# A change to a kernel

A Trainium2 kernel in Tile for eight cores. Each change is traced through the code before it is run; then its result is given, and at the end why.

## The inputs

From the reference program:

~~~python
kernel_name = 'mk_seq_postln_d1_jaxref_r4_5de41b'
~~~

The reference program's inputs, by name, type and shape, before any split over the cores:

~~~text
L0_attn_embedded: bfloat16 [8, 512, 256]
L0_attn_Wq: bfloat16 [256, 256]
L0_attn_bq: bfloat16 [256]
L0_attn_Wk: bfloat16 [256, 256]
L0_attn_bk: bfloat16 [256]
L0_attn_Wv: bfloat16 [256, 256]
L0_attn_bv: bfloat16 [256]
L0_attn_gamma: bfloat16 [256]
L0_attn_beta: bfloat16 [256]
L0_ffn_w1_w: bfloat16 [1024, 256]
L0_ffn_w1_s: bfloat16 [1024]
L0_ffn_w2_w: bfloat16 [1024, 256]
L0_ffn_w2_s: bfloat16 [1024]
L0_ffn_h1_w: bfloat16 [1024, 1024]
L0_ffn_h1_s: bfloat16 [1024]
L0_ffn_h2_w: bfloat16 [1024, 1024]
L0_ffn_h2_s: bfloat16 [1024]
L0_ffn_w3_w: bfloat16 [256, 1024]
L0_ffn_w3_s: bfloat16 [256]
~~~

## The kernel

This version passes the check below.

~~~python
import concourse.bass as bass
from concourse import mybir
from concourse.masks import make_identity
BF = mybir.dt.bfloat16
F32 = mybir.dt.float32
ACT = mybir.ActivationFunctionType
ALU = mybir.AluOpType
AX = mybir.AxisListType
def input_shard_spec():
    return {"L0_attn_embedded": (("core_a", "core_b", "hbm"), None, None)}
def kernel(tc, ins, outs):
    nc = tc.nc
    out = outs[0]
    x_d = ins["L0_attn_embedded"][0]
    SC = 1.0 / float(512.0 ** 0.5)
    EPS = 1e-5
    from contextlib import ExitStack
    with ExitStack() as es:
        cp = es.enter_context(tc.sbuf_pool(name="consts", bufs=1))
        wp = es.enter_context(tc.sbuf_pool(name="weights", bufs=1))
        ap_ = es.enter_context(tc.sbuf_pool(name="acts", bufs=1))
        pp = es.enter_context(tc.sbuf_pool(name="probs", bufs=4))
        tp = es.enter_context(tc.sbuf_pool(name="tmp", bufs=2))
        ps_s = es.enter_context(tc.psum_pool(name="ps_s", bufs=3))
        ps_t = es.enter_context(tc.psum_pool(name="ps_t", bufs=3))
        ps_a = es.enter_context(tc.psum_pool(name="ps_a", bufs=1))
        ps_m = es.enter_context(tc.psum_pool(name="ps_m", bufs=1))
        ET = mybir.EngineType
        es.enter_context(tc.manual_schedule(engines={ET.PE, ET.Activation, ET.DVE, ET.Pool, ET.SP}))
        wz = cp.tile([128, 512], BF, name="wz")
        nc.vector.memset(wz[:], 0.0)
        def warm(n=1):
            wm = ps_m.tile([128, 256], F32, name="mm")
            for _ in range(n):
                nc.tensor.matmul(wm[:], wz[:, 0:128], wz[:, 0:256], start=True, stop=True)
        warm(18)
        wqP = wp.tile([128, 2, 16, 32], BF, name="wqP")
        wkP = wp.tile([128, 2, 16, 32], BF, name="wkP")
        nc.gpsimd.memset(wqP[:], 0.0)
        nc.vector.memset(wkP[:], 0.0)
        def wload(name, d, rows, cols):
            t = wp.tile([128, cols // 128, rows], BF, name=name)
            nc.sync.dma_start_transpose(out=t[:], in_=d)
            return t
        xT = wload("xT", x_d, 512, 256)
        wqT = wload("wqT", ins["L0_attn_Wq"][:, :], 256, 256)
        wkT = wload("wkT", ins["L0_attn_Wk"][:, :], 256, 256)
        wvT = wload("wvT", ins["L0_attn_Wv"][:, :], 256, 256)
        w1T = wload("w1T", ins["L0_ffn_w1_w"][:, :], 1024, 256)
        w2T = wload("w2T", ins["L0_ffn_w2_w"][:, :], 1024, 256)
        h1T = wload("h1T", ins["L0_ffn_h1_w"][:, :], 1024, 1024)
        h2T = wload("h2T", ins["L0_ffn_h2_w"][:, :], 1024, 1024)
        w3T = wload("w3T", ins["L0_ffn_w3_w"][:, :], 256, 1024)
        brow = cp.tile([1, 2, 16, 32], BF, name="brow")
        nc.vector.memset(brow[:], 0.0)
        nc.vector.memset(brow[:, 1, :, 16:17], 1.0)
        nc.scalar.dma_start(out=brow[:, 0, :, 0:16], in_=ins["L0_attn_bq"][:].rearrange("(o h d) -> o h d", o=1, d=16))
        nc.scalar.dma_start(out=brow[:, 1, :, 0:16], in_=ins["L0_attn_bk"][:].rearrange("(o h d) -> o h d", o=1, d=16))
        bvb = cp.tile([128, 256], BF, name="bvb")
        nc.scalar.dma_start(out=bvb[:], in_=ins["L0_attn_bv"][:].partition_broadcast(128))
        x_sb = ap_.tile([128, 4, 256], BF, name="x_sb")
        scr = cp.tile([16, 128], BF, name="scr")
        s1r = cp.tile([128, 1024], BF, name="s1r")
        s2r = cp.tile([128, 1024], BF, name="s2r")
        gam = cp.tile([128, 256], BF, name="gam")
        bet = cp.tile([128, 256], BF, name="bet")
        w3s = cp.tile([128, 256], BF, name="w3s")
        ident = cp.tile([128, 128], BF, name="ident")
        make_identity(nc, ident[:])
        one1 = cp.tile([1, 1], BF, name="one1")
        nc.vector.memset(one1[:], 1.0)
        mps = [cp.tile([128, 4, 32], BF, name="mpad%d" % i) for i in range(4)]
        for m_ in mps:
            nc.vector.memset(m_[:], 0.0)
        vone = cp.tile([128, 32], BF, name="vone")
        nc.vector.memset(vone[:], 0.0)
        nc.vector.memset(vone[:, 16:17], 1.0)
        mhalf = cp.tile([128, 1], F32, name="mhalf")
        nc.vector.memset(mhalf[:], -0.5)
        def padw(P_, T_, eng):
            o, i = P_[:, :, :, 0:16], T_[:].rearrange("p a (h d) -> p a h d", d=16)
            if eng is nc.scalar:
                eng.copy(o, i)
            else:
                eng.tensor_copy(o, i)
        bps = ps_m.tile([128, 8], F32, name="mm")
        for j in range(2):
            for g in range(4):
                nc.tensor.matmul(bps[:, 4 * j + g:4 * j + g + 1],
                                 brow[:, j, 4 * g:4 * g + 4, :].rearrange("p h d -> p (h d)"), one1[:],
                                 start=True, stop=True)
        bcol = cp.tile([128, 8], F32, name="bcol")
        nc.vector.tensor_copy(bcol[:], bps[:])
        scol = cp.tile([128, 16], F32, name="scol")
        def mk_scol():
            sps = ps_m.tile([128, 16], BF, name="mm")
            nc.tensor.transpose(sps[:], scr[:], ident[0:16, 0:16])
            nc.vector.tensor_copy(scol[:], sps[:])
        qT = ap_.tile([128, 4, 512], BF, name="qT")
        kT = ap_.tile([128, 4, 512], BF, name="kT")
        qA = ap_.tile([128, 4, 512], BF, name="qA")
        vF = ap_.tile([128, 4, 16, 32], BF, name="vF")
        vZ = ap_.tile([128, 4, 16, 32], BF, name="vZ")
        nc.gpsimd.memset(vF[:], 0.0)
        nc.gpsimd.memset(vF[:, :, :, 16:17], 1.0)
        nc.gpsimd.memset(vZ[:], 0.0)
        nc.gpsimd.dma_start(out=x_sb[:], in_=x_d.rearrange("(t p) c -> p t c", p=128))
        nc.gpsimd.dma_start(out=s1r[:], in_=ins["L0_ffn_w1_s"][:].partition_broadcast(128))
        nc.gpsimd.dma_start(out=s2r[:], in_=ins["L0_ffn_w2_s"][:].partition_broadcast(128))
        for i, n in enumerate(["h1_s", "h2_s"]):
            nc.gpsimd.dma_start(out=scr[8 * i:8 * i + 8, :], in_=ins["L0_ffn_" + n][:].rearrange("(a b) -> a b", b=128))
        nc.gpsimd.dma_start(out=gam[:], in_=ins["L0_attn_gamma"][:].partition_broadcast(128))
        nc.gpsimd.dma_start(out=bet[:], in_=ins["L0_attn_beta"][:].partition_broadcast(128))
        nc.gpsimd.dma_start(out=w3s[:], in_=ins["L0_ffn_w3_s"][:].partition_broadcast(128))
        def proj_qk(dst, wP, j, g, pool, nm, eng):
            p = pool.tile([128, 512], F32, name=nm)
            for a in range(2):
                nc.tensor.matmul(p[:], wP[:, a, 4 * g:4 * g + 4, :].rearrange("p h d -> p (h d)"), xT[:, a, :],
                                 start=(a == 0), stop=(a == 1))
            bias = bcol[:, 4 * j + g:4 * j + g + 1]
            if eng is nc.scalar:
                nc.scalar.activation(dst[:, g, :], p[:], ACT.Identity, bias=bias)
            else:
                nc.vector.tensor_scalar(out=dst[:, g, :], in0=p[:], scalar1=bias, scalar2=None, op0=ALU.add)
        def proj_half(dst, wP, j, g, f):
            c = slice(256 * f, 256 * f + 256)
            p = ps_t.tile([128, 256], F32, name="st")
            for a in range(2):
                nc.tensor.matmul(p[:], wP[:, a, 4 * g:4 * g + 4, :].rearrange("p h d -> p (h d)"), xT[:, a, c],
                                 start=(a == 0), stop=(a == 1))
            nc.scalar.activation(dst[:, g, c], p[:], ACT.Identity, bias=bcol[:, 4 * j + g:4 * j + g + 1])
        def proj_v(kt):
            p = ps_t.tile([128, 256], F32, name="st")
            for a in range(2):
                nc.tensor.matmul(p[:], xT[:, a, kt * 128:(kt + 1) * 128], wvT[:, a, :], start=(a == 0), stop=(a == 1))
            vr = tp.tile([128, 256], BF, name="vr")
            nc.scalar.copy(vr[:], p[:])
            h = lambda t: t.rearrange("p (h d) -> p h d", d=16)
            nc.gpsimd.tensor_tensor(out=vZ[:, kt, :, 0:16], in0=h(vr[:]), in1=h(bvb[:]), op=ALU.add)
            nc.gpsimd.tensor_copy(vF[:, kt, :, 0:16], vZ[:, kt, :, 0:16])
        def s_head(u, hh):
            g, qt = divmod(u, 4)
            r = slice(32 * hh, 32 * hh + 32)
            s = ps_s.tile([128, 512], F32, name="s")
            nc.tensor.matmul(s[:], qT[r, g, qt * 128:(qt + 1) * 128], kT[r, g, :], start=True, stop=True)
            nc.vector.tensor_reduce(out=mps[u % 4][:, hh, 16:17], in_=s[:], axis=AX.X, op=ALU.max, negate=True)
        def q_part(u):
            g, qt = divmod(u, 4)
            c = slice(qt * 128, qt * 128 + 128)
            p = ps_m.tile([128, 128], F32, name="mm")
            nc.tensor.matmul(p[:], mps[u % 4][:].rearrange("p h d -> p (h d)"), ident[:], start=True, stop=False)
            nc.tensor.matmul(p[:], ident[:], qT[:, g, c], start=False, stop=True)
            nc.scalar.copy(qA[:, g, c], p[:])
        avs = [None] * 4
        Ps = {}
        def t_head(u, hh):
            g, qt = divmod(u, 4)
            c = slice(qt * 128, qt * 128 + 128)
            if hh == 0:
                Ps[u] = pp.tile([128, 4, 4, 128], BF, name="P")
            r = slice(32 * hh, 32 * hh + 32)
            st = ps_t.tile([128, 4, 128], F32, name="st")
            for kt in range(4):
                nc.tensor.matmul(st[:, kt, :], kT[r, g, kt * 128:(kt + 1) * 128], qA[r, g, c], start=True, stop=True)
            nc.scalar.activation(Ps[u][:, hh], st[:], ACT.Exp, scale=SC)
        def quad(si, u, hs):
            tiles = []
            for i in si:
                uu, hh = divmod(i, 4)
                g, qt = divmod(uu, 4)
                r = slice(32 * hh, 32 * hh + 32)
                s_ = ps_s.tile([128, 512], F32, name="s")
                nc.tensor.matmul(s_[:], qT[r, g, qt * 128:(qt + 1) * 128], kT[r, g, :], start=True, stop=True)
                tiles.append((uu, hh, s_))
            if hs:
                g, qt = divmod(u, 4)
                c = slice(qt * 128, qt * 128 + 128)
                if hs[0] == 0:
                    Ps[u] = pp.tile([128, 4, 4, 128], BF, name="P")
                late = not si and hs[0] == 2
                sts = [(ps_s if late else ps_t).tile([128, 4, 128], F32, name="s" if late else "st") for _ in hs]
                for kt in range(4):
                    for hh, st in zip(hs, sts):
                        r = slice(32 * hh, 32 * hh + 32)
                        nc.tensor.matmul(st[:, kt, :], kT[r, g, kt * 128:(kt + 1) * 128], qA[r, g, c], start=True, stop=True)
                for hh, st in zip(hs, sts):
                    nc.scalar.activation(Ps[u][:, hh], st[:], ACT.Exp, scale=SC)
            for uu, hh, s_ in tiles:
                nc.vector.tensor_reduce(out=mps[uu % 4][:, hh, 16:17], in_=s_[:], axis=AX.X, op=ALU.max, negate=True)
        Pms = {}
        def mask(u):
            g, qt = divmod(u, 4)
            Pms[u] = pp.tile([128, 4, 128], BF, name="Pm")
            nc.gpsimd.affine_select(out=Pms[u][:], in_=Ps[u][:, :, qt, :], pattern=[[0, 4], [-1, 128]],
                                    compare_op=ALU.is_ge, fill=0.0, base=0, channel_multiplier=1)
        def av_part(u):
            g, qt = divmod(u, 4)
            if qt == 0:
                avs[g] = ps_a.tile([128, 512], F32, name="av")
            av = avs[g]
            c = slice(qt * 128, qt * 128 + 128)
            P, Pm = Ps.pop(u), Pms.pop(u)
            mms = [(kt, "F" if kt > qt else "1", False) for kt in range(4)] + [(qt, "Z", True)]
            for n, (kt, w, masked) in enumerate(mms):
                for hh in range(4):
                    r = slice(32 * hh, 32 * hh + 32)
                    W = vone[:] if w == "1" else (vF if w == "F" else vZ)[:, kt, 4 * g + hh, :]
                    nc.tensor.matmul(av[r, c], W, Pm[:, hh, :] if masked else P[:, hh, kt, :],
                                     start=(n == 0), stop=(n == 4), skip_group_check=True)
        x1 = ap_.tile([128, 4, 256], BF, name="x1")
        x1T = ap_.tile([128, 2, 512], BF, name="x1T")
        xb = ap_.tile([128, 4, 256], F32, name="xb")
        def stats(src):
            st6 = tp.tile([128, 6], F32, name="st6")
            mv = tp.tile([128, 2], F32, name="mv")
            rs = tp.tile([128, 1], F32, name="rs")
            nc.vector.bn_stats(st6[:], src)
            nc.vector.bn_aggr(mv[:], st6[:])
            nc.vector.tensor_scalar(out=rs[:], in0=mv[:, 1:2], scalar1=EPS, scalar2=None, op0=ALU.add)
            nc.gpsimd.tensor_tensor(out=rs[:], in0=rs[:], in1=mhalf[:], op=ALU.pow)
            return mv, rs
        def z_steps(g):
            fast = g > 0
            T = {}
            def tr():
                T["zt"] = tp.tile([128, 16, 32], F32, name="zt")
                nc.vector.transpose(out=T["zt"][:], in_=avs[g][:].rearrange("p (t j) -> p j t", j=16))
            def rec():
                T["rd"] = tp.tile([128, 16, 1], F32, name="rd")
                nc.vector.reciprocal(T["rd"][:], T["zt"][:, :, 16:17])
            eng = nc.vector if fast else nc.gpsimd
            def mul():
                T["y"] = tp.tile([128, 16, 16], F32, name="y")
                eng.tensor_tensor(out=T["y"][:], in0=T["zt"][:, :, 0:16], in1=T["rd"][:].to_broadcast([128, 16, 16]), op=ALU.mult)
                T["yf"] = T["y"][:].rearrange("p j d -> p (j d)")
            def add():
                eng.tensor_tensor(out=T["yf"], in0=T["yf"], in1=x_sb[:, g, :], op=ALU.add)
            def mkstats(key, nm):
                def bn():
                    T["st6"] = tp.tile([128, 6], F32, name="st6")
                    nc.vector.bn_stats(T["st6"][:], T[key])
                def agg():
                    T["mv"] = tp.tile([128, 2], F32, name="mv")
                    nc.vector.bn_aggr(T["mv"][:], T["st6"][:])
                def rs():
                    T["rs"] = tp.tile([128, 1], F32, name="rs")
                    nc.vector.tensor_scalar(out=T["rs"][:], in0=T["mv"][:, 1:2], scalar1=EPS, scalar2=None, op0=ALU.add)
                    nc.gpsimd.tensor_tensor(out=T["rs"][:], in0=T["rs"][:], in1=mhalf[:], op=ALU.pow)
                def nmr():
                    T["nm"] = tp.tile([128, 1], F32, name="nm")
                    nc.vector.scalar_tensor_tensor(out=T["nm"][:], in0=T["mv"][:, 0:1], scalar=-1.0, in1=T["rs"][:],
                                                   op0=ALU.mult, op1=ALU.mult)
                return [bn, agg, rs] + ([nmr] if nm else [])
            def yn():
                T["yn"] = tp.tile([128, 256], F32, name="yn")
                T["ynf"] = T["yn"][:]
            def n1f():
                yn()
                nc.vector.scalar_tensor_tensor(out=T["ynf"], in0=T["yf"], scalar=T["mv"][:, 0:1], in1=gam[:],
                                               op0=ALU.subtract, op1=ALU.mult)
            def n2f():
                nc.vector.scalar_tensor_tensor(out=T["ynf"], in0=T["ynf"], scalar=T["rs"][:], in1=xb[:, g, :],
                                               op0=ALU.mult, op1=ALU.add)
            def n3f():
                nc.vector.tensor_scalar(out=x1[:, g, :], in0=T["ynf"], scalar1=T["mv"][:, 0:1], scalar2=T["rs"][:],
                                        op0=ALU.subtract, op1=ALU.mult)
            def n1s():
                yn()
                nc.scalar.activation(T["ynf"], T["yf"], ACT.Identity, bias=T["nm"][:], scale=T["rs"][:])
            def n2s():
                nc.gpsimd.tensor_tensor(out=T["ynf"], in0=T["ynf"], in1=gam[:], op=ALU.mult)
                nc.gpsimd.tensor_tensor(out=T["ynf"], in0=T["ynf"], in1=xb[:, g, :], op=ALU.add)
            def n3s():
                nc.scalar.activation(x1[:, g, :], T["ynf"], ACT.Identity, bias=T["nm"][:], scale=T["rs"][:])
            def pt():
                T["p"] = ps_m.tile([128, 2, 128], BF, name="mm")
                for a in range(2):
                    nc.tensor.transpose(T["p"][:, a, :], x1[:, g, a * 128:(a + 1) * 128], ident[:])
            def cp_():
                nc.scalar.copy(x1T[:, :, g * 128:(g + 1) * 128], T["p"][:])
            def nop():
                pass
            N = [nop]
            if fast:
                return ([tr, rec, mul, add] + mkstats("yf", False) + N + [n1f, n2f] + mkstats("ynf", False) + N * 2
                        + [n3f] + N * 3 + [pt, cp_])
            return ([tr, rec, mul, add] + N * 2 + mkstats("yf", True)[:3] + N + mkstats("yf", True)[3:] + N + [n1s, n2s] + N * 2
                    + mkstats("ynf", True)[:3] + N + mkstats("ynf", True)[3:] + N + [n3s] + N + [pt, cp_])
        hA = ap_.tile([128, 8, 512], BF, name="hA")
        hB = ap_.tile([128, 8, 512], BF, name="hB")
        mine = ap_.tile([128, 4, 256], BF, name="mine")
        w1S = wp.tile([128, 2, 1024], BF, name="w1S")
        w2S = wp.tile([128, 2, 1024], BF, name="w2S")
        def l1(tk, ots, pool, nm):
            w = tk.stop - tk.start
            n = len(ots)
            T = {}
            def mm():
                T["ab"] = pool.tile([128, 2, n, w], F32, name=nm)
                for j, W in enumerate((w1S, w2S)):
                    for i, ot in enumerate(ots):
                        for a in range(2):
                            nc.tensor.matmul(T["ab"][:, j, i, :], W[:, a, ot * 128:ot * 128 + 128], x1T[:, a, tk],
                                             start=(a == 0), stop=(a == 1))
            def act():
                T["t"] = tp.tile([128, n, w], F32, name="si", bufs=3)
                nc.scalar.activation(T["t"][:], T["ab"][:, 0], ACT.Tanh, scale=0.5)
            def dve():
                T["u"] = tp.tile([128, n, w], F32, name="su", bufs=3)
                nc.vector.scalar_tensor_tensor(out=T["u"][:], in0=T["t"][:], scalar=1.0, in1=T["ab"][:, 0],
                                               op0=ALU.add, op1=ALU.mult)
            def pool_():
                nc.vector.scalar_tensor_tensor(out=hA[:, ots[0]:ots[0] + n, tk], in0=T["ab"][:, 1], scalar=0.5, in1=T["u"][:],
                                               op0=ALU.mult, op1=ALU.mult)
            return [mm, act, dve, pool_]
        def l1e(tk, ots, pool, nm):
            n, w = len(ots), tk.stop - tk.start
            T = {}
            def mm():
                T["ab"] = pool.tile([128, 2, n, w], F32, name=nm)
                for j, W in enumerate((w1S, w2S)):
                    for i, ot in enumerate(ots):
                        for a in range(2):
                            nc.tensor.matmul(T["ab"][:, j, i, :], W[:, a, ot * 128:ot * 128 + 128], x1T[:, a, tk],
                                             start=(a == 0), stop=(a == 1))
            def ev():
                T["c"] = tp.tile([128, 2, n, w], BF, name="eab", bufs=2)
                nc.scalar.copy(T["c"][:], T["ab"][:])
            def act():
                T["t"] = tp.tile([128, n, w], BF, name="et", bufs=2)
                nc.scalar.activation(T["t"][:], T["c"][:, 0], ACT.Tanh, scale=0.5)
            def pool_():
                T["u"] = tp.tile([128, n, w], BF, name="eu", bufs=2)
                nc.gpsimd.tensor_scalar(out=T["u"][:], in0=T["t"][:], scalar1=0.5, scalar2=0.5, op0=ALU.mult, op1=ALU.add)
                nc.gpsimd.tensor_tensor(out=T["u"][:], in0=T["u"][:], in1=T["c"][:, 0], op=ALU.mult)
            def dve():
                nc.vector.tensor_tensor(out=hA[:, ots[0]:ots[0] + n, tk], in0=T["c"][:, 1], in1=T["u"][:], op=ALU.mult)
            return [mm, ev, act, pool_, dve]
        def hid(f, src, W, dst, so, o2):
            tk = slice(f * 256, f * 256 + 256)
            p = ps_t.tile([128, 2, 256], F32, name="st")
            for i in range(2):
                ot = 2 * o2 + i
                for k in range(8):
                    nc.tensor.matmul(p[:, i, :], W[:, k, ot * 128:ot * 128 + 128], src[:, k, tk], start=(k == 0), stop=(k == 7))
            for i in range(2):
                ot = 2 * o2 + i
                nc.scalar.activation(dst[:, ot, tk], p[:, i, :], ACT.Gelu, scale=scol[:, so + ot:so + ot + 1])
        hP = ap_.tile([128, 8, 256], BF, name="hP")
        def hid_pre(g, q):
            p = ps_t.tile([128, 2, 128], F32, name="st")
            for i in range(2):
                for k in range(8):
                    nc.tensor.matmul(p[:, i, :], h1T[:, k, (2 * q + i) * 128:(2 * q + i) * 128 + 128],
                                     hA[:, k, 128 * g:128 * g + 128], start=(k == 0), stop=(k == 7))
            nc.vector.tensor_copy(hP[:, 2 * q:2 * q + 2, 128 * g:128 * g + 128], p[:])
        def hid_g(g, q, pool, nm):
            tk = slice(128 * g, 128 * g + 128)
            p = pool.tile([128, 2, 128], F32, name=nm)
            for i in range(2):
                for k in range(8):
                    nc.tensor.matmul(p[:, i, :], h2T[:, k, (2 * q + i) * 128:(2 * q + i) * 128 + 128],
                                     hB[:, k, tk], start=(k == 0), stop=(k == 7))
            for i in range(2):
                ot = 2 * q + i
                nc.scalar.activation(hA[:, ot, tk], p[:, i, :], ACT.Gelu, scale=scol[:, 8 + ot:9 + ot])
        def gelu_pre(q):
            for ot in (2 * q, 2 * q + 1):
                nc.scalar.activation(hB[:, ot, 0:256], hP[:, ot, :], ACT.Gelu, scale=scol[:, ot:ot + 1])
        w3S = wp.tile([128, 8, 256], BF, name="w3S")
        def w3_mm(o, g, ks):
            if ks[0] == 0:
                nc.tensor.matmul(o[:], ident[:], x1[:, g, :], start=True, stop=False)
            for k in ks:
                nc.tensor.matmul(o[:], hA[:, k, g * 128:g * 128 + 128], w3S[:, k, :], start=False, stop=(k == 7))
        def w3_fin(os_, gs):
            st6 = [tp.tile([128, 6], F32, name="st6") for _ in gs]
            mv = [tp.tile([128, 2], F32, name="mv") for _ in gs]
            rs = [tp.tile([128, 1], F32, name="rs") for _ in gs]
            R = range(len(gs))
            for i in R:
                nc.vector.bn_stats(st6[i][:], os_[i][:])
            for i in R:
                nc.vector.bn_aggr(mv[i][:], st6[i][:])
            for i in R:
                nc.vector.tensor_scalar(out=rs[i][:], in0=mv[i][:, 1:2], scalar1=EPS, scalar2=None, op0=ALU.add)
            for i in R:
                nc.gpsimd.tensor_tensor(out=rs[i][:], in0=rs[i][:], in1=mhalf[:], op=ALU.pow)
            for i in R:
                nc.vector.tensor_scalar(out=mine[:, gs[i], :], in0=os_[i][:], scalar1=mv[i][:, 0:1], scalar2=rs[i][:],
                                        op0=ALU.subtract, op1=ALU.mult)
        every = ap_.tile([128, 8, 4, 256], BF, name="every")
        def send(g0, n):
            dst = every[:, :, g0:g0 + n, :]
            with tc.collective(replica_groups=[list(range(8))], shared_outs=[dst], sems=1) as cc:
                (recv,) = cc.sems
                cc.remote_dma_broadcast_einops(dst.rearrange("p r t c -> p r (t c)"),
                                               mine[:, g0:g0 + n, :].rearrange("p t c -> p (t c)"),
                                               remote_sem=recv, repeat="R p f -> S p R f")
                cc.wait_inc(recv, 16, acquire=[dst])
            for g in range(g0, g0 + n):
                nc.sync.dma_start(out=out[:, 128 * g:128 * g + 128, :].rearrange("r p c -> p r c"), in_=every[:, :, g, :])
        padw(wqP, wqT, nc.vector)
        padw(wkP, wkT, nc.vector)
        proj_qk(qT, wqP, 0, 0, ps_s, "s", nc.scalar)
        p0 = ps_t.tile([128, 512], F32, name="st")
        for a in range(2):
            nc.tensor.matmul(p0[:], wkP[:, a, 0:4, :].rearrange("p h d -> p (h d)"), xT[:, a, :], start=(a == 0), stop=(a == 1))
        nc.vector.tensor_scalar(out=kT[:, 0, 0:256], in0=p0[:, 0:256], scalar1=bcol[:, 4:5], scalar2=None, op0=ALU.add)
        nc.scalar.activation(kT[:, 0, 256:512], p0[:, 256:512], ACT.Identity, bias=bcol[:, 4:5])
        for hh in range(4):
            s_head(0, hh)
        proj_v(0)
        for hh in range(4):
            s_head(1, hh)
            if hh == 1:
                q_part(0)
                proj_v(1)
        s_head(2, 0)
        s_head(2, 1)
        later = [[] for _ in range(64 + 40)]
        for i, kt in ((0, 2), (2, 3)):
            later[i].append(lambda kt=kt: proj_v(kt))
        for i, g, d in ((1, 1, 1), (10, 2, 3), (24, 3, 3)):
            for n in range(4):
                dst, wP, j, f = (kT, wkP, 1, n) if n < 2 else (qT, wqP, 0, n - 2)
                later[i + d * n].append(lambda dst=dst, wP=wP, j=j, g=g, f=f: proj_half(dst, wP, j, g, f))
        later[22].append(mk_scol)
        for q in range(16):
            j, a, hf = q // 8, (q // 4) % 2, q % 4
            later[8 + 2 * q].append(lambda j=j, a=a, c=slice(256 * hf, 256 * hf + 256): nc.gpsimd.tensor_tensor(
                out=(w1S, w2S)[j][:, a, c], in0=(w1T, w2T)[j][:, a, c], in1=(s1r, s2r)[j][:, c], op=ALU.mult))
        for g in range(4):
            later[12 * g].append(lambda g=g: nc.gpsimd.tensor_tensor(
                out=xb[:, g, :], in0=x_sb[:, g, :], in1=bet[:], op=ALU.add))
        def fold3(k):
            nc.gpsimd.tensor_tensor(out=w3S[:, k, :], in0=w3T[:, k, :], in1=w3s[:], op=ALU.mult)
        E0, H0, E1 = (44, 46, 48, 50), (56, 58, 60, 62), (57, 59, 61, 63)
        zend = []
        for g in range(4):
            base = 16 * g + 18
            st = z_steps(g)
            while (base + len(st) - 2) % 4 != 2:
                st.insert(-2, lambda: None)
            for i, f in enumerate(st):
                later[base + i].append(f)
            zend.append(base + i)
        for p, s0 in enumerate(E0):
            for d, f in zip((0, 0, 1, 2, 4), l1e(slice(0, 128), [2 * p, 2 * p + 1], ps_s, "s")):
                later[s0 + d].append(f)
        for p, s0 in enumerate(H0):
            later[s0].append(lambda p=p: hid_pre(0, p))
        for p, s0 in enumerate(E1):
            for i, f in enumerate(l1(slice(128, 256), [2 * p, 2 * p + 1], ps_s, "s")):
                later[s0].append(f)
        last = 72
        assert len(later) > max(zend)
        WARM = (0, 0)
        for u in range(18):
            for d in range(2):
                i0 = 4 * u + 2 * d + 10
                if WARM[0] <= u < WARM[1]:
                    warm(2)
                quad([i for i in (i0, i0 + 1) if i < 64], u, [2 * d, 2 * d + 1] if u < 16 else [])
                if d == 0 and u + 1 < 16:
                    q_part(u + 1)
                if d == 1 and u < 16:
                    mask(u)
                if d == 1 and 1 <= u <= 16:
                    av_part(u - 1)
                for f in later[4 * u + 2 * d] + later[4 * u + 2 * d + 1]:
                    f()
        for l in later[72:last]:
            for f in l:
                f()
        fl = [f for l in later[max(last, 72):] for f in l]
        def nxt(n):
            for _ in range(n):
                if fl:
                    fl.pop(0)()
        def l1g(g, p, pool=ps_s, nm="s"):
            for f in l1(slice(128 * g, 128 * g + 128), [2 * p, 2 * p + 1], pool, nm):
                f()
        for q in range(4):
            hid_pre(1, q)
            gelu_pre(q)
            nxt((4, 3, len(fl) - 2, 0)[q])
        for p in range(4):
            l1g(2, p, *((ps_s, "s") if p < 3 else (ps_t, "st")))
        nxt(99)
        for k in range(8):
            fold3(k)
        for o2 in range(4):
            hid(0, hB, h2T, hA, 8, o2)
            l1g(3, o2)
        def w3_all(g):
            o = ps_s.tile([128, 256], F32, name="s")
            w3_mm(o, g, range(8))
            w3_fin([o], [g])
            send(g, 1)
        w3_all(0)
        for o2 in range(4):
            hid(1, hA, h1T, hB, 0, o2)
        w3_all(1)
        for q in range(4):
            hid_g(2, q, ps_t, "st")
        hid_g(3, 0, ps_t, "st")
        w3_all(2)
        for q in range(1, 4):
            hid_g(3, q, ps_t, "st")
        w3_all(3)
~~~

## The check

Each version is built for the chip and then run in the instruction-level simulator with its race detector on. The run must end, and the outputs must be finite and agree with the reference within bounds. A version can fail by a data race, a semaphore race, a deadlock, NaN or inf, wrong values, a read of memory that it has not written, or a refusal by the build. The simulator fills memory that was never written with NaN and refuses most reads of bytes that still belong to an earlier tile. Tile gives a tile its slot at its first write; tiles of one tag take their slots in the order in which the code first writes them, while other ready work may be reordered; a deadlock over slots is found when the kernel is built. The race detector takes semaphore waits and drains, with what follows from them, as order. Queue order serves between TensorE's matmuls and transposes, except in the row-tile case below; on another engine it does not order a compute instruction's write after an earlier compute instruction's read, whatever the distance. It also counts as data races, when nothing orders them, two engines on one PSUM bank and 32-partition quadrant, reads included; two matmuls from different row tiles of one tiling mode into one bank and quadrant; and two Pool instructions in which different Q7 cores both read or both write the same 16 partitions, the cores being counted from each operand's start partition. A wait on an engine's compute instruction covers its earlier compute instructions. Most reads of SBUF or PSUM bytes last written under another tensor's name are refused, padding included.

## Change 1, to the kernel above

~~~diff
--- before.py
+++ after.py
@@ -435,7 +435,7 @@
                 out=xb[:, g, :], in0=x_sb[:, g, :], in1=bet[:], op=ALU.add))
         def fold3(k):
             nc.gpsimd.tensor_tensor(out=w3S[:, k, :], in0=w3T[:, k, :], in1=w3s[:], op=ALU.mult)
-        E0, H0, E1 = (44, 46, 48, 50), (56, 58, 60, 62), (57, 59, 61, 63)
+        E0, H0, E1 = (44, 45, 46, 48), (60, 61, 62, 63), (56, 57, 58, 59)
         zend = []
         for g in range(4):
             base = 16 * g + 18
~~~

### Trace

1. The one hunk rewrites one line of tuples.
 - E0 goes from (44,46,48,50) to (44,45,46,48): start indices of `l1e` on tokens 0:128 (`ps_s` tag "s", `tp` tags eab, et, eu with bufs=2, `hA[:, :, 0:128]`).
 - H0 goes from (56,58,60,62) to (60,61,62,63): `hid_pre(0, p)` (`ps_t` "st", `hP[:, :, 0:128]`).
 - E1 goes from (57,59,61,63) to (56,57,58,59): `l1` on tokens 128:256 (`ps_s` "s", si, su).

2. Is x1T for group 0 written before E0? The slow z list has 26 entries and base 18. 18+24=42 and 42%4=2, so nothing is inserted. `pt` sits at 42 and `cp_` at 43. E0 starts at 44, in the next block. The last w1S/w2S fold is at 8+2*15=38. Inputs are written.

3. Is x1T for group 1 written before E1, now at 56? The fast list has 21 entries and base 34. 34+19=53 gives remainder 1, so one entry is inserted; `pt` is at 54 and `cp_` at 55. Index 56 is in the following block. The margin is one index, but the write comes first in the code, so Tile records the read after it.

4. E0 by hand, with offsets (0,0,1,2,4):
 - 44: mm0, ev0.
 - 45: act0, mm1, ev1.
 - 46: pool0, act1, mm2, ev2.
 - 47: pool1, act2.
 - 48: dve0, pool2, mm3, ev3.
 - 49: dve1, act3.
 - 50: dve2, pool3.
 - 52: dve3.

5. The eab tag has two slots, and ev2 needs c0's slot. c0's last reader is dve0, at 48 and thus later in the code than ev2. Before the change ev2 was at 48, behind dve0. Now ACT stops at ev2 until DVE reaches dve0. Is there a cycle?
 - On DVE, before dve0, come z1's `rs` at 46 and the reductions of `quad` in block 48 (scores 58, 59).
 - Those need PE. The "s" order is t54, t55, ab0, ab1, t56, t57, ab2, t58, t59. With three slots, ab1 takes t54's, t56 t55's, t57 ab0's, ab2 ab1's, t58 t56's, t59 t57's. These need reductions and ev0, ev1, all ahead of ev2; none needs ev2.
 - Score matmuls precede the "st" matmuls in `quad`, so t58 and t59 do not wait for block 48's exponentials.
 - dve0 needs pool0, which needs act0, ahead of ev2 on ACT. Pool's earlier `mask(11)` needs exponentials also ahead of ev2; its pow needs only DVE's `rs`.
 No edge returns to ev2. It is a stall, not a loop.

6. ev3 at 48 likewise needs c1, last read by dve1 at 49. DVE runs dve0, `n3f`, dve1. `n3f` needs the pow from 46; dve1 needs pool1, which needs act1, placed before ev2. ab3 can take ab2's slot after ev2. For et, act2 waits on pool0 and act3 on pool1; for eu, pool2 waits on dve0 and pool3 on dve1. All are free of ev3. Schedulable with each engine in code order; tracing is complete before scheduling, so those releases are known.

7. Could reusing c0's slot race with act0, an ACT read before an ACT write? dve0 waits for pool0, which waited for act0, and ev2 waits for dve0. That chain orders the read, so queue order is not relied on. The reads by Pool and DVE are on the same chain.

8. E1 runs mm, act, dve, pool_ whole at each index. From 54 on `si` is empty, so the d=1 quads put two "st" tiles into `ps_s`. The order is late pair at 54, ab0, ab1, late pair at 58, ab2, ab3, late pair at 62. Every tile's readers are emitted before the third later tile. Each ab is 2*2*128*4 = 2048 bytes, one bank. ACT's tanh precedes DVE's reads of ab through `T["t"]`, so the engines do not meet in that bank.

9. H0 at 60 reads `hA[:, k, 0:128]` for all eight k; dve3 at 52 completes them. Its "st" tiles follow the two exponential tiles of block 60 and are evacuated by the `tensor_copy` in the same call; block 62's exponentials use "s". The tail's `gelu_pre(q)` reads hP after both `hid_pre(0, ·)` at 63 and `hid_pre(1, q)`. E1's columns 128:256 are finished at 59, before `hid_pre(1, 0)`.

10. Do values or coverage change? All four pairs of E0, E1 and H0 still run once, and every index is below 72, inside the u loop. Operands and engines are unchanged; no space is added.

11. Weighing: the riskiest new access is ev2 writing the eab slot that dve0 still reads later in code order. It is closed by dve0's needs, `T["u"]` from pool0 and reductions of t58/t59, none depending on ACT past ev2. The remaining doubt is a builder that refuses such a forward slot wait. Forecast: the version should pass.

Verdict before the run: it passes the check (chance of passing: 77 in 100).

### Result

The version passed the check.

## Why change 1 passed

A near version read memory that it had not written, or went out of bounds:

~~~text
concourse.bass_interp.WorkerFailure: Worker process crashed during simulation: 1 (exit code 1), 2 (exit code 1), 3 (exit code 1), 4 (exit code 1), 5 (exit code 1), 6 (exit code 1), 7 (exit code 1), 8 (exit code 1)
Worker 1 raised RuntimeError: Attempt to read data for sbuf tensor x1T_229 (id: 43) accessed memory that's uninitialized
(The other workers' errors are in this exception's `raised`, and on stderr.)
~~~

From that version to this one:

~~~diff
--- before.py
+++ after.py
@@ -436,5 +436,5 @@
         def fold3(k):
             nc.gpsimd.tensor_tensor(out=w3S[:, k, :], in0=w3T[:, k, :], in1=w3s[:], op=ALU.mult)
-        E0, H0, E1 = (44, 45, 46, 48), (59, 61, 62, 63), (54, 56, 57, 58)
+        E0, H0, E1 = (44, 45, 46, 48), (60, 61, 62, 63), (56, 57, 58, 59)
         zend = []
         for g in range(4):
~~~

The place nearest to breaking is `l1`'s read of `x1T[:, a, tk]` for tokens 128:256. Its only writer is group 1's `cp_`, `nc.scalar.copy(x1T[:, :, g * 128:(g + 1) * 128], T["p"][:])`. The 21 fast steps start at 34. The loop `while (base + len(st) - 2) % 4 != 2` inserts one step, putting `pt` at 54 and `cp_` at 55. E1 now starts at 56, in the next block, so the copy is written first and Tile orders the read behind it.

The near version started E1 at 54. The loop calls `later[54] + later[55]`, so the whole first `l1` was issued before `cp_`, and the read found nothing written: `x1T_229 ... uninitialized`. Its `hid_pre(0, 0)` at 59 reads `h1T` and `hA[:, :, 0:128]`, the latter complete after index 52, and never `x1T`, so H0 is not the cause.

The rule comes from code and message: Tile orders a read only after writes already issued in the code.

The E0 shift is a second risk. The copy `ev` of pair 2 (46) reuses the "eab" slot that pair 0's `dve` (48) still reads. That `dve` needs nothing behind the copy on ACT, so it is a stall.

On a chip. No chip run of this version is shown, and a pass in the simulator leaves that open.

The trace in hindsight. The forecast was right. Step 3 decided it: its recount of `pt` at 54 and `cp_` at 55, with "The margin is one index", is exactly what the near version overran. Steps 5 to 7 close the other real risk, the "eab" slot held across engines, with correct slot and index counts. Step 11 ranks that slot as the riskiest access, while the near run shows the `x1T` margin failing when overrun. The pass settles step 11's "remaining doubt", a builder that refuses such a forward slot wait: this one was built and ran in the simulator. Nothing rested on left-out lines.

To carry over. When start indices in a hand-made issue table move earlier, compute the final index of each producer step, inserted padding included, and confirm that every consumer of its bytes is issued after it, also within a pair of indices run together. Then check that each slot reused before its last reader in code order has no path back to the waiting write.
